# A change to a kernel

A Trainium2 kernel in Tile for eight cores. Each change is traced through the code before it is run; then its result is given, and at the end why.

## The inputs

From the reference program:

~~~python
kernel_name = 'mk_conv_attn_hybrid_d2_conv_nchw256_r4_436eb7'
~~~

The reference program's inputs, by name, type and shape, before any split over the cores:

~~~text
x: bfloat16 [16, 64, 16, 16]
L0_conv_W1: bfloat16 [64, 64]
L0_conv_b1: bfloat16 [64]
L0_conv_Wl: bfloat16 [9, 256, 128]
L0_conv_bl: bfloat16 [9, 128]
L0_conv_Wr: bfloat16 [9, 256, 128]
L0_conv_Wf: bfloat16 [128, 256]
L0_conv_bf: bfloat16 [256]
L0_conv_W2: bfloat16 [64, 64]
L0_conv_b2: bfloat16 [64]
L1_attn_W_in: bfloat16 [64, 256]
L1_attn_b_in: bfloat16 [256]
L1_attn_W_conv: bfloat16 [128, 128]
L1_attn_b_conv: bfloat16 [128]
L1_attn_A_log: bfloat16 [128, 16]
L1_attn_W_bc: bfloat16 [128, 32]
L1_attn_b_bc: bfloat16 [32]
L1_attn_W_dt: bfloat16 [128, 128]
L1_attn_b_dt: bfloat16 [128]
L1_attn_W_out: bfloat16 [128, 64]
L1_attn_b_out: bfloat16 [64]
L1_ffn_Wr: bfloat16 [64, 8]
L1_ffn_br: bfloat16 [8]
L1_ffn_ln_g: bfloat16 [8, 64]
L1_ffn_ln_b: bfloat16 [8, 64]
L1_ffn_W1: bfloat16 [8, 64, 256]
L1_ffn_b1: bfloat16 [8, 256]
L1_ffn_W2: bfloat16 [8, 256, 64]
L1_ffn_b2: bfloat16 [8, 64]
~~~

## The kernel

This version passes the check below. Parts that the changes do not touch are left out, as marked.

~~~python
import contextlib
import ml_dtypes
import numpy as np
import concourse.bass as bass
import concourse.tile as tile
from concourse import mybir
F = mybir.ActivationFunctionType
A = mybir.AluOpType
BF = mybir.dt.bfloat16
F32 = mybir.dt.float32
EDGES = [("A", "B"), ("B", "A"), ("A", "C"), ("C", "A"), ("B", "C"), ("C", "B"), ("A", "A"), ("B", "B"), ("C", "C")]
NODES = {"A": (0, 32), "B": (32, 48), "C": (48, 64)}
TYPES = "ABC"
def input_shard_spec():
    return {"x": (("core_a", "core_b", "hbm"), None, None, None)}
def const_tables():
    eye = np.eye(128, dtype=np.float32)
    M = np.zeros((128, 134), np.float32)
    mask = np.zeros((128, 134), np.float32)
    ind9 = np.zeros((128, 128), np.float32)
    for b in range(2):
        M[np.arange(64), 64 * b + np.arange(64)] = 1
# ... lines 23 to 37 left out
    diag8 = np.tile(np.eye(8, dtype=np.float32).reshape(1, 64), (128, 1))
    S = np.zeros((128, 16, 8, 16), np.float32)
# ... lines 40 to 56 left out
def kernel(tc, ins, outs):
# ... lines 58 to 68 left out
    ):
        def mm(dt=F32):
            return pmm.tile([128, 512], dt, name="mm")
        def big():
            return pbig.tile([128, 2, 256], F32, name="big")
        def W(shape, name, dt=BF):
            return wp.tile(shape, dt, name=name)
# ... lines 76 to 127 left out
        R = W([128, 2, 72], "R")
# ... lines 129 to 175 left out
        S = c3[:].rearrange("p (g m) -> p g m", g=16)
        junk = py.tile([128, 512], F32, name="yp")
        def warm(n, cols=512):
            for _ in range(n):
                nc.tensor.matmul(junk[:, 0:cols], wz[:, 0:128], wz[:, 0:cols], start=True, stop=True)
# ... lines 181 to 200 left out
        po = py.tile([128, 512], F32, name="yp")
# ... lines 202 to 235 left out
        for i, (src, dst) in enumerate(EDGES):
            lo, hi = NODES[dst]
            m = 128 + 2 * TYPES.index(src)
            for j in range(2):
                nc.tensor.matmul(
                    ov[:, :, lo:hi], wl[:, i, j, :],
                    hf[:, j, m : m + 2].unsqueeze(2).broadcast_to([128, 2, hi - lo]),
                    start=False, stop=(i == 8 and j == 1),
                )
        pw2 = mm(BF)
        nc.tensor.transpose(pw2[:, 0:128], w2bd[:], ident)
        w2T = W([128, 128], "w2T")
        nc.vector.tensor_copy(w2T[:], pw2[:, 0:128])
        orl = W([128, 128], "orl")
        nc.scalar.activation(orl[:], po[:, 0:128], F.Relu, scale=1.0 / 3)
        pT2 = mm(BF)
        nc.tensor.transpose(pT2[:, 0:128], win[:, 0:128], ident)
        winT = W([128, 128], "winT")
# ... lines 254 to 257 left out
        w2c = W([128, 128], "w2c")
        nc.scalar.copy(w2c[:], pw2c[:, 0:128])
        of = W([128, 256], "of")
        nc.vector.tensor_copy(of[:], pf[:, 0, :])
        b2bc = b2col[:, 0:1].broadcast_to([128, 256])
        nc.tensor.matmul(pxcv, cent, x[:], start=True, stop=False)
        nc.tensor.matmul(pxcv, cent, b2bc, start=False, stop=False)
        nc.tensor.matmul(pxcv, w2c[:], of[:], start=False, stop=True)
        pT = mm(BF)
        nc.tensor.transpose(pT[:, 0:32], vec[:], ident[0:32, 0:32])
        vt = W([128, 32], "vt", F32)
# ... lines 269 to 274 left out
        for b in range(2):
            r = slice(64 * b, 64 * b + 64)
            nc.vector.tensor_copy(wfu[r, b, :], pwf[r, 0:128])
            nc.gpsimd.tensor_copy(wing[r, b, :], win[r, 128:256])
        sq = W([128, 256], "sq")
        nc.scalar.activation(sq[:], pxcv, F.Square)
# ... lines 281 to 285 left out
        nc.vector.tensor_add(bfu[:, 0:1], pwf[:, 128:129], vt[:, 18:19])
        nc.vector.tensor_scalar(bfu[:, 1:2], bfu[:, 0:1], -1.0, None, A.mult)
        warm(1)
        pvv = big()
# ... lines 290 to 293 left out
        lr = W([128, 2, 256], "lr", F32)
        nc.scalar.activation(lr[:, 0, :], pvv[:, 0, :], F.Ln, bias=epsb[:])
        nc.scalar.activation(lr[:, 0, :], lr[:, 0, :], F.Exp, scale=-0.5)
        nc.tensor.matmul(pvv[:, 1, :], bd, sq[:], start=True, stop=True)
        tch = W([128, 256], "tch")
        pt = py.tile([128, 512], F32, name="yp")
# ... lines 300 to 304 left out
        wbr = W([128, 2, 8, 16], "wbr")
        nc.gpsimd.tensor_copy(wbr[:], wbc[:].rearrange("p (k n) -> p k n", k=2).unsqueeze(2).broadcast_to([128, 2, 8, 16]))
        w1a = W([128, 8, 256], "w1a")
        nc.gpsimd.memset(w1a[64:128], 0.0)
        xas = [W([128, 256], f"xa{b}") for b in range(2)]
        for b in range(2):
            nc.gpsimd.memset(xas[b][64:128, :], 0.0)
            nc.gpsimd.memset(xas[b][64:65, :], 1.0)
        nvt = W([128, 32], "nvt", F32)
        xc = W([128, 2, 256], "xc")
# ... lines 315 to 323 left out
        def sigmoid(src, nbias, shape, name):
            e = sp.tile(shape, F32, name=name)
            nc.scalar.activation(e[:], src, F.Exp, bias=nbias, scale=-1.0)
            nc.scalar.activation(e[:], e[:], F.Ln, bias=1.0)
            nc.scalar.activation(e[:], e[:], F.Exp, scale=-1.0)
            return e
        def front_a(b):
            if b == 0:
                z = W([128, 256], "z0", F32)
                nc.vector.tensor_mul(z[:], pz0[:, 0, :], lr[:, 0, :])
            else:
                pz = big()
                nc.tensor.matmul(pz[:, 0, :], wfu[:, b, :], xl[:], start=True, stop=True)
                z = pz[:, 0, :]
            e = sigmoid(z[:] if b == 0 else z, bfu[:, 1:2], [128, 256], "sg")
            yield
            nc.vector.scalar_tensor_tensor(xc[:, b, :], z[:] if b == 0 else z, bfu[:, 0:1], e[:], A.add, A.mult)
        def front_b(b):
            pdt, pbc = big(), big()
            nc.tensor.matmul(pdt[:, 0, :], wdt[:], xc[:, b, :], start=True, stop=True)
            if b == 0:
                pdt2 = py.tile([128, 512], F32, name="yp")
# ... lines 346 to 348 left out
            e2 = sp.tile([128, 256], F32, name="sp")
            nc.scalar.activation(e2[:], pdt[:, 0, :], F.Exp, bias=vt[:, 19:20])
            nc.scalar.activation(e2[:], e2[:], F.Ln, bias=1.0)
            m30 = sp.tile([128, 256], F32, name="m30")
            if b == 0:
                for k in range(2):
                    nc.scalar.activation(bcs[b][k][:], pbc[:, k, :], F.Identity, bias=vt[:, 20 + k : 21 + k])
                nc.scalar.copy(tch[:], pt[:, 0:256])
                nc.vector.tensor_scalar(m30[:], pdt2[:, 0:256], vt[:, 19:20], 30.0, A.add, A.max)
                nc.vector.memset(dt[:, b, 0:1], 1e30)
                nc.vector.tensor_tensor(dt[:, b, 1:256], e2[:, 1:256], m30[:, 1:256], A.min)
                nc.vector.scalar_tensor_tensor(u[:, b, 0:1], e2[:, 0:1], m30[:, 0:1], xc[:, b, 0:1], A.min, A.mult)
                nc.vector.tensor_mul(u[:, b, 1:256], dt[:, b, 1:256], xc[:, b, 1:256])
            else:
                nc.scalar.activation(m30[:], pdt[:, 0, :], F.Relu, bias=b30[:])
                for k in range(2):
                    nc.scalar.activation(bcs[b][k][:], pbc[:, k, :], F.Identity, bias=vt[:, 20 + k : 21 + k])
                yield
                nc.vector.scalar_tensor_tensor(dt[:, b, :], m30[:], 30.0, e2[:], A.add, A.min)
                yield
                nc.vector.tensor_mul(u[:, b, :], dt[:, b, :], xc[:, b, :])
            for gi in range(4 if b == 0 else 0, 16):
                nc.sync.dma_start(out=uss[b][:, gi, :], in_=u[8 * gi : 8 * gi + 8, b, :].unsqueeze(1).broadcast_to([8, 16, 256]))
            if b == 1:
                yield
                nc.vector.memset(dt[:, b, 0:1], 1e30)
        def gates_a():
            pgt = big()
            for b in range(2):
                nc.tensor.matmul(pgt[:, b, :], wing[:, b, :], xl[:], start=True, stop=True)
            e = sigmoid(pgt[:], nvt[:, 17:18], [128, 2, 256], "sgg")
            yield
            nc.vector.scalar_tensor_tensor(gate[:], pgt[:], vt[:, 17:18], e[:], A.add, A.mult)
        def prep_a():
            pl = mm(BF)
            nc.tensor.transpose(pl[0:64, 0:16], lgb[:], ident[0:16, 0:16])
            nc.vector.tensor_scalar(lgbT[:, 0:8], pl[0:64, 0:8], (1.0 + 1e-5) ** -0.5, None, A.mult)
            nc.vector.tensor_copy(lgbT[:, 8:16], pl[0:64, 8:16])
            nc.vector.tensor_scalar(nvt[:], vt[:], -1.0, None, A.mult)
            nc.vector.tensor_scalar(aneg[:], aneg[:], -1.0, None, A.mult)
            nc.vector.tensor_scalar(b30[:], vt[:, 19:20], -30.0, None, A.add)
        def prep_w1(es):
            for e in es:
                nc.vector.tensor_scalar(w1a[0:64, e, :], w1f[:, e, :], lgbT[:, e : e + 1], None, A.mult)
        def prep_b():
            zb = W([64, 8, 8], "zb")
            nc.gpsimd.tensor_mul(zb[:], diag8[0:64, :].rearrange("p (e k) -> p e k", e=8), lgbT[:, 8:16].unsqueeze(2).broadcast_to([64, 8, 8]))
            pr = mm()
            c64 = cent[0:64, 0:64]
            nc.tensor.matmul(pr[0:64, 0:8], c64, wrt[:], start=True, stop=True)
            nc.tensor.matmul(pr[64:128, 0:8], c64, wrt[:], start=True, stop=True)
            nc.tensor.matmul(pr[:, 8:16], ones[:, 0:128], brr[:], start=True, stop=True)
            pwT = mm(BF)
            nc.tensor.transpose(pwT[0:64, 0:128], wout[:], ident)
            nc.scalar.copy(R[0:64, 0, 64:72], pr[0:64, 0:8])
            nc.scalar.copy(R[64:128, 1, 64:72], pr[64:128, 0:8])
            nc.scalar.copy(brb[:], pr[:, 8:16])
            nc.scalar.copy(woT[:, 0:128], pwT[0:64, 0:128])
            yield
            pbb = mm()
            nc.tensor.matmul(pbb[0:8, 0:256], ident[0:8, 0:8], b1f[:], start=True, stop=False)
            for e in range(8):
                nc.tensor.matmul(pbb[0:8, 0:256], zb[:, e, :], w1f[:, e, :], start=False, stop=(e == 7))
            b1e = W([8, 256], "b1e")
            nc.scalar.copy(b1e[:], pbb[0:8, 0:256])
            nc.sync.dma_start(out=w1a[64:65, :, :], in_=b1e[:])
            yield
            pwo = mm()
            nc.tensor.matmul(pwo[:, 0:8], woT[:, 0:128], R[0:64, 0, 64:72], start=True, stop=True)
            nc.tensor.matmul(pwo[0:1, 8:16], woT[:, 128:129], R[0:64, 0, 64:72], start=True, stop=True)
            nc.scalar.copy(wo[:, 64:72], pwo[:, 0:8])
            nc.scalar.copy(bo[:, 64:72], pwo[0:1, 8:16])
            yield
        mines = [W([128, 256], f"mine{b}") for b in range(2)]
        nc.gpsimd.tensor_copy(R[0:64, 0, 0:64], ident[0:64, 0:64])
        nc.gpsimd.tensor_copy(R[64:128, 1, 0:64], ident[64:128, 64:128])
        nc.gpsimd.tensor_copy(wo[:, 0:64], wout[:])
        yps, a_, bb_ = {}, {}, {}
        fl = lambda t: t[:].rearrange("p k t -> p (k t)")
        four = lambda t: fl(t).rearrange("p (g t) -> p g t", g=4)
        POOL_BB = (3, 6, 8, 12, 14)
        a1 = W([128, 2, 16, 128], "a1", F32)
# ... lines 431 to 434 left out
        def split(s):
            return (s - 8) // 4, 4 * (s % 4)
        def decay(s):
            b, c = divmod(s, 8)
            pa = big()
            for k in (0, 1, 0, 1) if s > 1 else (0, 1):
                nc.tensor.matmul(pa[:, k, :], S[:, 2 * c + k, :], dt[:, b, :], start=True, stop=True)
            if b == 0:
                a_[s] = ap_.tile([128, 2, 256], F32, name="a")
            for k in range(2):
                gi = 2 * c + k
                sc = aneg[:, gi : gi + 1]
                if b == 0:
                    nc.scalar.activation(a_[s][:, k, :], pa[:, k, :], F.Exp, scale=sc)
                else:
                    nc.scalar.activation(a1[:, :, gi, :], pa[:, k, :].rearrange("p (h t) -> p h t", h=2), F.Exp, scale=sc)
        def drive(s):
            b, c = divmod(s, 8)
            bb = cp.tile([128, 2, 256], BF, name="bb", bufs=6)
            eng = nc.gpsimd if s in POOL_BB else nc.vector
            if s < 2:
                brep = bcs[b][0][:].unsqueeze(1).broadcast_to([128, 2, 256])
                pu = mm()[:].rearrange("p (k t) -> p k t", k=2)
                for k in range(2):
                    nc.tensor.matmul(pu[:, k, :], S[:, 2 * c + k, :], u[:, b, :], start=True, stop=True)
                for k in (0, 1) if s == 0 else (slice(0, 2),):
                    nc.vector.tensor_mul(bb[:, k], pu[:, k], brep[:, k])
            elif b == 0:
                brep = bcs[b][0][:].unsqueeze(1).broadcast_to([128, 2, 256])
                eng.tensor_mul(bb[:], uss[b][:, 2 * c : 2 * c + 2, :], brep)
            else:
                h, g0 = split(s)
                brep = bcs[b][0][:, tss[h]].unsqueeze(1).broadcast_to([128, 4, 128])
                eng.tensor_mul(four(bb), uss[b][:, g0 : g0 + 4, tss[h]], brep)
            bb_[s] = bb
        hs = {}
        def scan(s):
            bb = fl(bb_.pop(s))
            op = nc.vector.tensor_tensor_scan
            if s < 8:
                h = cp.tile([128, 2, 256], BF, name="h")
                a = fl(a_.pop(s))
                for r in (slice(0, 256), slice(256, 512)) if s == 0 else (slice(0, 512),):
                    op(fl(h)[:, r], a[:, r], bb[:, r], 0.0, A.mult, A.add)
                hs[s] = h[:]
                return
            half, g0 = split(s)
            h = h1[:, g0 : g0 + 4, :] if half == 0 else four(cp.tile([128, 2, 256], BF, name="h"))
            op(h.rearrange("p g t -> p (g t)"), a1[:, half, g0 : g0 + 4, :].rearrange("p g t -> p (g t)"), bb, 0.0, A.mult, A.add)
            hs[s] = h
        def carry_a():
            nc.gpsimd.tensor_copy(a0[:], a1[:, 1, :, 0])
            nc.gpsimd.memset(a1[:, 1, :, 0], 0.0)
        def carry_b(lo, hi):
            nc.vector.tensor_mul(cy[:, lo:hi], a0[:, lo:hi], h1[:, lo:hi, 127])
        def carry_c(s):
            h, g0 = split(s)
            c0 = four(bb_[s])[:, :, 0]
            nc.vector.tensor_add(c0, c0, cy[:, g0 : g0 + 4])
        hcs = {}
        def read(s):
            b, c = divmod(s, 8)
            hc = cp.tile([128, 2, 256], BF, name="hc", bufs=6)
            eng = nc.vector if s == 15 else nc.gpsimd
            if b == 0:
                eng.tensor_mul(hc[:], hs.pop(s), bcs[b][1][:].unsqueeze(1).broadcast_to([128, 2, 256]))
            else:
                h, g0 = split(s)
                eng.tensor_mul(four(hc), hs.pop(s), bcs[b][1][:, tss[h]].unsqueeze(1).broadcast_to([128, 4, 128]))
            hcs[s] = hc
        def gather(s):
            hc = hcs.pop(s)
            if s < 8:
                key, g0, n, w = 0, 2 * s, 2, 256
                src = hc[:]
            else:
                h, g0 = split(s)
                key, n, w, src = 1 + h, 4, 128, four(hc)
            if g0 == 0:
                yps[key] = py.tile([128, 512], F32, name="yp")
            for k in range(n):
                gi = g0 + k
                nc.tensor.matmul(yps[key][:, 0:w], Ez[:, 120 - 8 * gi : 248 - 8 * gi], src[:, k, :], start=(gi == 0), stop=(gi == 15))
        eps = 1e-5
        eps2 = W([128, 1], "eps2", F32)
        nc.gpsimd.memset(eps2[:], eps * eps / (1.0 + eps))
        mh = W([128, 2], "mh", F32)
        nc.gpsimd.memset(mh[:], -0.5)
        epk = W([128, 2], "epk", F32)
        nc.gpsimd.memset(epk[:, 0:1], eps * eps / (1.0 + eps))
        nc.gpsimd.memset(epk[:, 1:2], eps)
        def warm2(n):
            for _ in range(n):
                t = big()
                nc.tensor.matmul(t[:].rearrange("p k t -> p (k t)"), wz[:, 0:128], wz[:], start=True, stop=True)
        b8 = lambda t: t.unsqueeze(2).broadcast_to([128, 2, 8])
        class Ffn:
            def __init__(self, b):
                self.b, self.r = b, slice(64 * b, 64 * b + 64)
                self.phs, self.hes, self.pyes, self.pes = {}, {}, {}, {}
            def head(self):
                self.p2 = mm()[:, 0:144].rearrange("p (i d) -> p i d", i=2)
                for i in range(2):
                    nc.tensor.matmul(self.p2[:, i, :], tch[:, tss[i]], R[:, self.b, :], start=(i == 0), stop=False)
                    nc.tensor.matmul(self.p2[:, i, :], ones[:, 0:128], bo[:], start=False, stop=False)
            def tokens(self):
                yg = sp.tile([128, 256], BF, name="yg")
                nc.vector.tensor_mul(yg[:], yps[self.b][:, 0:256], gate[:, self.b, :])
                for i in range(2):
                    nc.tensor.matmul(self.p2[:, i, :], yg[:, tss[i]], wo[:], start=False, stop=(i == 1))
            def stats(self):
                s6 = sp.tile([128, 2, 6], F32, name="s6")
                self.mv2 = sp.tile([128, 2, 2], F32, name="mv2")
                for i in range(2):
                    nc.vector.bn_stats(s6[:, i, :], self.p2[:, i, 0:64])
                for i in range(2):
                    nc.vector.bn_aggr(self.mv2[:, i, :], s6[:, i, :])
                self.rs = sp.tile([128, 2, 2], F32, name="rs")
                var = self.mv2[:, :, 1]
                if self.b == 0:
                    nc.scalar.activation(self.rs[:, 0, :], var, F.Ln, bias=eps2[:])
                    nc.scalar.activation(self.rs[:, 1, :], var, F.Ln, bias=epsb[:])
                    nc.scalar.activation(self.rs[:], self.rs[:], F.Exp, scale=-0.5)
                    nc.scalar.preload_act_table_set("gelu_and_others")
                else:
                    vv = sp.tile([128, 2, 2], F32, name="vv")
                    nc.vector.tensor_tensor(vv[:], var.unsqueeze(1).broadcast_to([128, 2, 2]), epk[:].unsqueeze(2).broadcast_to([128, 2, 2]), A.add)
                    for k in range(2):
                        nc.gpsimd.tensor_tensor(self.rs[:, k, :], vv[:, k, :], mh[:], A.pow)
            def prenorm(self):
                self.nmr = sp.tile([128, 2], F32, name="nmr")
                nc.vector.scalar_tensor_tensor(self.nmr[:], self.mv2[:, :, 0], -1.0, self.rs[:, 0, :], A.mult, A.mult)
            def norm(self):
                xt = sp.tile([128, 2, 64], BF, name="xt")
                px = pbig.tile([128, 1024], BF, name="big")
                mv2, rs, p2 = self.mv2, self.rs, self.p2
                xa = xas[self.b]
                nmr = self.nmr
                for i in range(2):
                    if self.b == 0:
                        nc.scalar.activation(xt[:, i, :], p2[:, i, 0:64], F.Identity, bias=nmr[:, i : i + 1], scale=rs[:, 0, i : i + 1])
                    else:
                        nc.vector.tensor_scalar(xt[:, i, :], p2[:, i, 0:64], mv2[:, i, 0:1], rs[:, 0, i : i + 1], A.subtract, A.mult)
                    nc.tensor.transpose(px[0:64, tss[i]], xt[:, i, :], ident)
                self.tb = sp.tile([128, 2, 64], BF, name="tb")
                nc.scalar.copy(self.tb[:], p2[:, :, 0:64])
                if self.b == 0:
                    nc.scalar.copy(xa[0:64, :], px[0:64, 0:256])
                else:
                    nc.vector.tensor_copy(xa[0:64, :], px[0:64, 0:256])
            def route(self):
                self.lg = sp.tile([128, 2, 8], F32, name="lg")
                self.m8 = sp.tile([128, 2, 8], F32, name="m8")
                for i in range(2):
                    nc.vector.scalar_tensor_tensor(self.lg[:, i, :], self.p2[:, i, 64:72], self.rs[:, 1, i : i + 1], brb[:], A.mult, A.add)
                for i in range(2):
                    nc.vector.max(self.m8[:, i, :], self.lg[:, i, :])
                self.df = sp.tile([128, 2], F32, name="df")
                nc.vector.tensor_sub(self.df[:], self.m8[:, :, 0], self.m8[:, :, 1])
                self.wt = sp.tile([128, 2, 8], F32, name="wt")
                self.wa = sp.tile([128, 2, 8], F32, name="wa")
                nc.vector.tensor_tensor(self.wa[:], self.lg[:], b8(self.m8[:, :, 1]), A.is_ge)
                nc.vector.tensor_tensor(self.wt[:], self.lg[:], b8(self.m8[:, :, 0]), A.is_ge)
            def tanh(self):
                self.th = sp.tile([128, 2], F32, name="th")
                nc.scalar.activation(self.th[:], self.df[:], F.Tanh, scale=0.5)
            def w2(self):
                self.w2s = sp.tile([128, 2], F32, name="w2s")
                nc.scalar.activation(self.w2s[:], self.th[:], F.Copy, bias=0.5, scale=-0.5)
            def weights(self):
                wt, wa = self.wt, self.wa
                self.wtb = wtb = sp.tile([128, 2, 8], BF, name="wtb")
                self.wT = sp.tile([8, 256], BF, name="wT")
                nc.vector.tensor_mul(wa[:], wa[:], b8(self.w2s[:]))
                nc.vector.tensor_mul(wt[:], wt[:], b8(self.th[:]))
                nc.vector.tensor_add(wtb[:], wt[:], wa[:])
                nc.vector.tensor_add(wt[:], wt[:], wa[:])
            def weights_t(self):
                pwt = pbig.tile([128, 1024], BF, name="big") if self.b == 0 else pmm.tile([128, 1024], BF, name="mm")
                for i in range(2):
                    nc.tensor.transpose(pwt[0:8, tss[i]], self.wtb[:, i, :], ident)
                (nc.scalar.copy if self.b == 0 else nc.vector.tensor_copy)(self.wT[:], pwt[0:8, 0:256])
            def hidden(self, e):
                self.phs[e] = big()
                for j in (0, 1):
                    nc.tensor.matmul(self.phs[e][:, j, :], w1a[:, e, :].rearrange("p (f j) -> p j f", j=2)[:, j, :], xas[self.b][:], start=True, stop=True)
            def residual(self):
                self.pfin = mm()
                for i in range(2):
                    nc.tensor.matmul(self.pfin[self.r, tss[i]], self.tb[:, i, :], ident, start=(i == 0), stop=False)
            def gelu(self, e):
                self.hes[e] = cp.tile([128, 2, 256], BF, name="he", bufs=6)
                nc.scalar.activation(self.hes[e][:], self.phs.pop(e)[:], F.Gelu)
            def down(self, es, k):
                y = self.pyes[k] = py.tile([128, 2, 2, 64], F32, name="yp")
                for n, e in enumerate(es):
                    he = self.hes.pop(e)
                    for i in range(2):
                        for j in range(2):
                            nc.tensor.matmul(y[:, i, n, :], he[:, j, tss[i]], w2f[:, e, j, :], start=(n == 0 and i == 0 and j == 0), stop=(e == es[-1] and i == 1 and j == 1))
                    yield
            def weigh(self, es, k):
                n, e = len(es), es[0]
                self.pes[k] = cp.tile([128, 2, 2, 64], BF, name="pe", bufs=5)
                nc.vector.tensor_mul(self.pes[k][:, :, 0:n, :], self.pyes.pop(k)[:, :, 0:n, :], self.wt[:, :, e : e + n].unsqueeze(3).broadcast_to([128, 2, n, 64]))
            def total(self, es, k, last=False):
                pe = self.pes.pop(k)
                for i in range(2):
                    for m in range(len(es)):
                        nc.tensor.matmul(self.pfin[self.r, tss[i]], pe[:, i, m, :], ident, start=False, stop=(last and i == 1 and m == len(es) - 1))
            def bias(self):
                nc.tensor.matmul(self.pfin[self.r, 0:256], b2f[:], self.wT[:], start=False, stop=False)
            def done(self):
                (nc.vector.tensor_copy if self.b == 0 else nc.scalar.copy)(mines[self.b][self.r, :], self.pfin[self.r, 0:256])
        class Half:
            def __init__(self, h):
                self.h, self.t = h, tss[h]
                self.phs, self.hes, self.pyes, self.pes = {}, {}, {}, {}
            def tokens(self):
                if self.h == 0:
                    sh["p2"] = mm()
                p2 = self.p2 = sh["p2"][:, 72 * self.h : 72 * self.h + 72]
                nc.tensor.matmul(p2, tch[:, self.t], R[:, 1, :], start=True, stop=False)
                nc.tensor.matmul(p2, ones[:, 0:128], bo[:], start=False, stop=False)
                yg = sp.tile([128, 128], BF, name="ygh")
                nc.vector.tensor_mul(yg[:], yps[1 + self.h][:, 0:128], gate[:, 1, self.t])
                nc.tensor.matmul(p2, yg[:], wo[:], start=False, stop=True)
            def stats(self):
                s6 = sp.tile([128, 6], F32, name="s6h")
                self.mv2 = sp.tile([128, 2], F32, name="mv2h")
                nc.vector.bn_stats(s6[:], self.p2[:, 0:64])
                nc.vector.bn_aggr(self.mv2[:], s6[:])
                self.rs = sp.tile([128, 2], F32, name="rsh")
                vv = sp.tile([128, 2], F32, name="vvh")
                nc.vector.tensor_tensor(vv[:], self.mv2[:, 1:2].broadcast_to([128, 2]), epk[:], A.add)
                nc.gpsimd.tensor_tensor(self.rs[:], vv[:], mh[:], A.pow)
            def norm(self):
                xt = sp.tile([128, 64], BF, name="xth")
                px = pbig.tile([128, 1024], BF, name="big")
                nc.vector.tensor_scalar(xt[:], self.p2[:, 0:64], self.mv2[:, 0:1], self.rs[:, 0:1], A.subtract, A.mult)
                nc.tensor.transpose(px[0:64, 0:128], xt[:], ident)
                (nc.scalar.copy if self.h == 0 else nc.vector.tensor_copy)(xas[1][0:64, self.t], px[0:64, 0:128])
            def keep(self):
                self.tb = sp.tile([128, 64], BF, name="tbh")
                nc.scalar.copy(self.tb[:], self.p2[:, 0:64])
            def route(self):
                lg = sp.tile([128, 8], F32, name="lgh")
                m8 = sp.tile([128, 8], F32, name="m8h")
                nc.vector.scalar_tensor_tensor(lg[:], self.p2[:, 64:72], self.rs[:, 1:2], brb[:], A.mult, A.add)
                nc.vector.max(m8[:], lg[:])
                self.df = sp.tile([128, 1], F32, name="dfh")
                nc.vector.tensor_sub(self.df[:], m8[:, 0:1], m8[:, 1:2])
                self.wt = sp.tile([128, 8], F32, name="wth")
                self.wa = sp.tile([128, 8], F32, name="wah")
                nc.vector.tensor_scalar(self.wa[:], lg[:], m8[:, 1:2], None, A.is_ge)
                nc.vector.tensor_scalar(self.wt[:], lg[:], m8[:, 0:1], None, A.is_ge)
            def tanh(self):
                self.th = sp.tile([128, 1], F32, name="thh")
                nc.scalar.activation(self.th[:], self.df[:], F.Tanh, scale=0.5)
            def weights(self):
                w2s = sp.tile([128, 1], F32, name="w2h")
                nc.vector.tensor_scalar(w2s[:], self.th[:], -0.5, 0.5, A.mult, A.add)
                nc.vector.tensor_scalar(self.wa[:], self.wa[:], w2s[:], None, A.mult)
                nc.vector.scalar_tensor_tensor(self.wt[:], self.wt[:], self.th[:], self.wa[:], A.mult, A.add)
                self.wtb = sp.tile([128, 8], BF, name="wtbh")
                nc.vector.tensor_copy(self.wtb[:], self.wt[:])
            def hidden(self, p):
                t = self.phs[p] = big()
                for n in range(2):
                    for j in range(2):
                        nc.tensor.matmul(t[:, n, tss[j]], w1a[:, 2 * p + n, :].rearrange("p (f j) -> p j f", j=2)[:, j, :], xas[1][:, self.t], start=True, stop=True)
            def gelu(self, p):
                self.hes[p] = cp.tile([128, 2, 256], BF, name="he", bufs=6)
                nc.scalar.activation(self.hes[p][:], self.phs.pop(p)[:], F.Gelu)
            def down(self, ps, p):
                if p == ps[0]:
                    self.pyes[ps] = py.tile([128, 8, 64], F32, name="yp")
                y, he = self.pyes[ps], self.hes.pop(p)
                for n in range(2):
                    for j in range(2):
                        nc.tensor.matmul(y[:, 2 * (p - ps[0]) + n, :], he[:, n, tss[j]], w2f[:, 2 * p + n, j, :], start=(p == ps[0] and n == 0 and j == 0), stop=(p == ps[-1] and n == 1 and j == 1))
            def weigh(self, ps):
                n, e = 2 * len(ps), 2 * ps[0]
                self.pes[ps] = cp.tile([128, 4, 64], BF, name="peh", bufs=5)
                nc.vector.tensor_mul(self.pes[ps][:, 0:n, :], self.pyes.pop(ps)[:, 0:n, :], self.wt[:, e : e + n].unsqueeze(2).broadcast_to([128, n, 64]))
            def residual(self):
                if self.h == 0:
                    sh["pfin"] = mm()
                nc.tensor.matmul(sh["pfin"][64:128, self.t], self.tb[:], ident, start=(self.h == 0), stop=False)
            def total(self, ps, last=False):
                pe = self.pes.pop(ps)
                n = 2 * len(ps)
                for m in range(n):
                    nc.tensor.matmul(sh["pfin"][64:128, self.t], pe[:, m, :], ident, start=False, stop=(last and m == n - 1))
        sh = {}
        def warm3(n):
            for _ in range(n):
                nc.tensor.matmul(sh["p2"][:, 256:512], wz[:, 0:128], wz[:, 0:256], start=True, stop=True)
        def bias1(halves):
            pwt = pmm.tile([128, 1024], BF, name="mm")
            for f in halves:
                nc.tensor.transpose(pwt[0:8, f.t], f.wtb[:], ident)
            wT = sp.tile([8, 256], BF, name="wT")
            nc.vector.tensor_copy(wT[:], pwt[0:8, 0:256])
            nc.tensor.matmul(sh["pfin"][64:128, 0:256], b2f[:], wT[:], start=False, stop=False)
        def finish(gn):
            for _ in gn:
                pass
        fa = [front_a(0), front_a(1)]
        fb = [front_b(0), front_b(1)]
        ga, pb = gates_a(), prep_b()
        next(fa[0])
        prep_a()
        nc.scalar.activation(lr[:, 1, :], pvv[:, 1, :], F.Ln, bias=epsb[:])
        nc.scalar.activation(lr[:, 1, :], lr[:, 1, :], F.Exp, scale=-0.5)
        nc.gpsimd.tensor_mul(xl[:], xcb[:], lr[:, 1, :])
        next(pb)
        warm(4)
        prep_w1(range(0, 3))
        finish(fa[0])
        prep_w1(range(3, 8))
        finish(fb[0])
        warm(2)
        decay(0)
        drive(0)
        decay(1)
        next(fa[1])
        warm(2)
        scan(0)
        drive(1)
        decay(2)
        f0, fh = Ffn(0), [Half(0), Half(1)]
        p, q_ = fh
        def fill(s):
            if s == 0:
                finish(fa[1])
                decay(3)
                next(pb)
            elif s == 1:
                next(fb[1])
                decay(4)
                next(pb)
            elif s == 2:
                next(fb[1])
                decay(5)
            elif s == 3:
                finish(fb[1])
                decay(6)
            elif s == 4:
                decay(7)
                next(ga)
            elif s == 5:
                decay(8)
            elif s == 6:
                decay(9)
                decay(10)
                finish(ga)
            elif s in (7, 8):
                decay(2 * s - 3)
                decay(2 * s - 2)
            elif s == 9:
                decay(15)
                carry_a()
                f0.head()
                drive(10)
                f0.tokens()
                drive(11)
            elif s == 10:
                f0.prenorm()
                f0.route()
                carry_b(0, 12)
                warm2(10)
                f0.norm()
                carry_c(12)
                f0.hidden(0)
                f0.hidden(1)
                f0.residual()
                f0.gelu(0)
                f0.tanh()
                f0.w2()
                f0.hidden(2)
            elif s == 11:
                carry_b(12, 16)
                carry_c(13)
                drive(15)
                f0.gelu(1)
                f0.hidden(3)
                d0 = f0.down((0, 1), 0)
                next(d0)
                next(d0)
                f0.gelu(2)
                gather(10)
                gather(11)
            elif s == 12:
                carry_c(14)
                f0.hidden(4)
                f0.gelu(3)
                f0.hidden(5)
                d0 = f0.down((2, 3), 1)
                next(d0)
                next(d0)
                f0.gelu(4)
                f0.hidden(6)
                f0.gelu(5)
                f0.hidden(7)
                f0.gelu(6)
                f0.gelu(7)
        for s in range(16):
            if 0 < s < 8 and 2 < s + 1 < 8 and s + 1 not in POOL_BB:
                drive(s + 1)
            if s == 0:
                drive(2)
            elif s == 3:
                next(fb[1])
            elif s == 9:
                drive(9)
                drive(13)
            if s == 14:
                p.tokens()
                carry_c(15)
            if s == 15:
                p.stats()
            if s == 10:
                f0.stats()
            if s:
                scan(s)
            if s + 2 in POOL_BB:
                drive(s + 2)
            read(s)
            if s >= 9 and s not in (12, 13):
                gather(s - 2)
            fill(s)
            if 2 <= s < 9:
                gather(s - 2)
            if s == 9:
                warm2(2)
        warm3(4)
        gather(14)
        warm3(2)
        gather(15)
        pairs = [(0, 1), (2, 3), (4, 5), (6, 7)]
        p.norm()
        q_.tokens()
        p.keep()
        f0.weights()
        p.hidden(0)
        p.hidden(1)
        p.gelu(0)
        f0.weigh(pairs[0], 0)
        f0.weights_t()
        p.gelu(1)
        finish(f0.down(pairs[2], 2))
        q_.stats()
        f0.total(pairs[0], 0)
        p.hidden(2)
        p.gelu(2)
        p.route()
        q_.norm()
        p.tanh()
        p.hidden(3)
        p.gelu(3)
        q_.hidden(0)
        q_.keep()
        f0.weigh(pairs[1], 1)
        finish(f0.down(pairs[3], 3))
        f0.total(pairs[1], 1)
        f0.bias()
        q_.hidden(1)
        q_.gelu(0)
        f0.weigh(pairs[2], 2)
        q_.route()
        q_.tanh()
        f0.weigh(pairs[3], 3)
        f0.total(pairs[2], 2)
        q_.hidden(2)
        q_.gelu(1)
        p.weights()
        q_.weights()
        f0.total(pairs[3], 3, True)
        f0.done()
        L, H, H2, H3 = (0, 1), (2, 3), (2,), (3,)
        p.residual()
        p.down(L, 0)
        p.down(L, 1)
        q_.residual()
        q_.hidden(3)
        q_.gelu(2)
        p.weigh(L)
        p.down(H, 2)
        p.down(H, 3)
        bias1(fh)
        q_.gelu(3)
        p.weigh(H)
        p.total(L)
        q_.down(L, 0)
        q_.down(L, 1)
        p.total(H)
        q_.weigh(L)
        q_.down(H2, 2)
        q_.total(L)
        q_.weigh(H2)
        q_.down(H3, 3)
        q_.total(H2)
        q_.weigh(H3)
        q_.total(H3, True)
        nc.scalar.copy(mines[1][64:128, :], sh["pfin"][64:128, 0:256])
        ordered.close()
        every = [W([128, 8, 256], f"every{b}") for b in range(2)]
        ov = out[:].rearrange("(r b) c h w -> b c r (h w)", r=8)
        for b in range(2):
            r = slice(64 * b, 64 * b + 64)
            with tc.collective(replica_groups=[list(range(8))], shared_outs=[every[b][r]], sems=1) as cc:
                (recv,) = cc.sems
                inc = cc.remote_dma_broadcast_einops(every[b][r], mines[b][r, :], remote_sem=recv, repeat="R p f -> S p R f")
                cc.wait_inc(recv, inc, acquire=[every[b][r]])
            nc.sync.dma_start(out=ov[b], in_=every[b][r])
~~~

## The check

Each version is built for the chip and then run in the instruction-level simulator with its race detector on. The run must end, and the outputs must be finite and agree with the reference within bounds. A version can fail by a data race, a semaphore race, a deadlock, NaN or inf, wrong values, a read of memory that it has not written, or a refusal by the build. The simulator fills memory that was never written with NaN and refuses most reads of bytes that still belong to an earlier tile. Tile gives a tile its slot at its first write; tiles of one tag take their slots in the order in which the code first writes them, while other ready work may be reordered; a deadlock over slots is found when the kernel is built.

## Change 1, to the kernel above

~~~diff
--- before.py
+++ after.py
@@ -605,15 +605,15 @@
                 wt, wa = self.wt, self.wa
                 self.wtb = wtb = sp.tile([128, 2, 8], BF, name="wtb")
                 self.wT = sp.tile([8, 256], BF, name="wT")
-                nc.vector.tensor_mul(wa[:], wa[:], b8(self.w2s[:]))
-                nc.vector.tensor_mul(wt[:], wt[:], b8(self.th[:]))
-                nc.vector.tensor_add(wtb[:], wt[:], wa[:])
-                nc.vector.tensor_add(wt[:], wt[:], wa[:])
+                nc.gpsimd.tensor_mul(wa[:], wa[:], b8(self.w2s[:]))
+                nc.gpsimd.tensor_mul(wt[:], wt[:], b8(self.th[:]))
+                nc.gpsimd.tensor_add(wt[:], wt[:], wa[:])
+                nc.gpsimd.tensor_copy(wtb[:], wt[:])
             def weights_t(self):
                 pwt = pbig.tile([128, 1024], BF, name="big") if self.b == 0 else pmm.tile([128, 1024], BF, name="mm")
                 for i in range(2):
                     nc.tensor.transpose(pwt[0:8, tss[i]], self.wtb[:, i, :], ident)
-                (nc.scalar.copy if self.b == 0 else nc.vector.tensor_copy)(self.wT[:], pwt[0:8, 0:256])
+                nc.vector.tensor_copy(self.wT[:], pwt[0:8, 0:256])
             def hidden(self, e):
                 self.phs[e] = big()
                 for j in (0, 1):
@@ -663,7 +663,9 @@
                 s6 = sp.tile([128, 6], F32, name="s6h")
                 self.mv2 = sp.tile([128, 2], F32, name="mv2h")
                 nc.vector.bn_stats(s6[:], self.p2[:, 0:64])
+                yield
                 nc.vector.bn_aggr(self.mv2[:], s6[:])
+                yield
                 self.rs = sp.tile([128, 2], F32, name="rsh")
                 vv = sp.tile([128, 2], F32, name="vvh")
                 nc.vector.tensor_tensor(vv[:], self.mv2[:, 1:2].broadcast_to([128, 2]), epk[:], A.add)
@@ -673,6 +675,7 @@
                 px = pbig.tile([128, 1024], BF, name="big")
                 nc.vector.tensor_scalar(xt[:], self.p2[:, 0:64], self.mv2[:, 0:1], self.rs[:, 0:1], A.subtract, A.mult)
                 nc.tensor.transpose(px[0:64, 0:128], xt[:], ident)
+                yield
                 (nc.scalar.copy if self.h == 0 else nc.vector.tensor_copy)(xas[1][0:64, self.t], px[0:64, 0:128])
             def keep(self):
                 self.tb = sp.tile([128, 64], BF, name="tbh")
@@ -693,11 +696,13 @@
                 nc.scalar.activation(self.th[:], self.df[:], F.Tanh, scale=0.5)
             def weights(self):
                 w2s = sp.tile([128, 1], F32, name="w2h")
-                nc.vector.tensor_scalar(w2s[:], self.th[:], -0.5, 0.5, A.mult, A.add)
-                nc.vector.tensor_scalar(self.wa[:], self.wa[:], w2s[:], None, A.mult)
-                nc.vector.scalar_tensor_tensor(self.wt[:], self.wt[:], self.th[:], self.wa[:], A.mult, A.add)
+                g8 = lambda v: v[:].broadcast_to([128, 8])
+                nc.gpsimd.tensor_scalar(w2s[:], self.th[:], -0.5, 0.5, A.mult, A.add)
+                nc.gpsimd.tensor_mul(self.wt[:], self.wt[:], g8(self.th))
+                nc.gpsimd.tensor_mul(self.wa[:], self.wa[:], g8(w2s))
+                nc.gpsimd.tensor_add(self.wt[:], self.wt[:], self.wa[:])
                 self.wtb = sp.tile([128, 8], BF, name="wtbh")
-                nc.vector.tensor_copy(self.wtb[:], self.wt[:])
+                nc.gpsimd.tensor_copy(self.wtb[:], self.wt[:])
             def hidden(self, p):
                 t = self.phs[p] = big()
                 for n in range(2):
@@ -816,7 +821,6 @@
             elif s == 11:
                 carry_b(12, 16)
                 carry_c(13)
-                drive(15)
                 f0.gelu(1)
                 f0.hidden(3)
                 d0 = f0.down((0, 1), 0)
@@ -826,7 +830,6 @@
                 gather(10)
                 gather(11)
             elif s == 12:
-                carry_c(14)
                 f0.hidden(4)
                 f0.gelu(3)
                 f0.hidden(5)
@@ -851,16 +854,23 @@
                 drive(13)
             if s == 14:
                 p.tokens()
+                carry_c(14)
+            if s == 15:
+                ps = p.stats()
+                next(ps)
+                drive(15)
+                next(ps)
                 carry_c(15)
-            if s == 15:
-                p.stats()
+                finish(ps)
             if s == 10:
                 f0.stats()
             if s:
                 scan(s)
-            if s + 2 in POOL_BB:
+            if s + 2 in POOL_BB and s != 12:
                 drive(s + 2)
             read(s)
+            if s == 10:
+                drive(14)
             if s >= 9 and s not in (12, 13):
                 gather(s - 2)
             fill(s)
@@ -873,66 +883,68 @@
         warm3(2)
         gather(15)
         pairs = [(0, 1), (2, 3), (4, 5), (6, 7)]
-        p.norm()
+        finish(p.norm())
         q_.tokens()
+        f0.weights()
         p.keep()
-        f0.weights()
         p.hidden(0)
         p.hidden(1)
         p.gelu(0)
+        p.gelu(1)
+        finish(q_.stats())
+        p.hidden(2)
+        p.hidden(3)
+        p.route()
+        p.gelu(2)
+        p.tanh()
+        p.gelu(3)
+        nb = q_.norm()
+        next(nb)
         f0.weigh(pairs[0], 0)
-        f0.weights_t()
-        p.gelu(1)
+        finish(nb)
+        p.weights()
+        q_.hidden(0)
+        q_.hidden(1)
         finish(f0.down(pairs[2], 2))
-        q_.stats()
-        f0.total(pairs[0], 0)
-        p.hidden(2)
-        p.gelu(2)
-        p.route()
-        q_.norm()
-        p.tanh()
-        p.hidden(3)
-        p.gelu(3)
-        q_.hidden(0)
         q_.keep()
-        f0.weigh(pairs[1], 1)
-        finish(f0.down(pairs[3], 3))
-        f0.total(pairs[1], 1)
-        f0.bias()
-        q_.hidden(1)
         q_.gelu(0)
-        f0.weigh(pairs[2], 2)
         q_.route()
         q_.tanh()
+        f0.weigh(pairs[1], 1)
+        q_.weights()
+        q_.gelu(1)
+        finish(f0.down(pairs[3], 3))
+        f0.total(pairs[0], 0)
+        f0.weights_t()
+        f0.weigh(pairs[2], 2)
+        f0.bias()
+        f0.total(pairs[1], 1)
         f0.weigh(pairs[3], 3)
-        f0.total(pairs[2], 2)
         q_.hidden(2)
-        q_.gelu(1)
-        p.weights()
-        q_.weights()
-        f0.total(pairs[3], 3, True)
-        f0.done()
         L, H, H2, H3 = (0, 1), (2, 3), (2,), (3,)
-        p.residual()
         p.down(L, 0)
         p.down(L, 1)
-        q_.residual()
+        f0.total(pairs[2], 2)
+        f0.total(pairs[3], 3, True)
+        q_.gelu(2)
         q_.hidden(3)
-        q_.gelu(2)
+        q_.gelu(3)
         p.weigh(L)
+        f0.done()
         p.down(H, 2)
         p.down(H, 3)
-        bias1(fh)
-        q_.gelu(3)
+        p.residual()
+        q_.residual()
+        p.total(L)
         p.weigh(H)
-        p.total(L)
         q_.down(L, 0)
         q_.down(L, 1)
+        bias1(fh)
+        q_.weigh(L)
         p.total(H)
-        q_.weigh(L)
         q_.down(H2, 2)
+        q_.weigh(H2)
         q_.total(L)
-        q_.weigh(H2)
         q_.down(H3, 3)
         q_.total(H2)
         q_.weigh(H3)
~~~

### Trace

1. Hunks in order.
 - `Ffn.weights`: four ops move from VectorE to GpSimd. The bf16 `wtb` becomes a copy of `wt`.
 - `weights_t`: the `wT` evacuation is always on VectorE.
 - `Half.stats` and `Half.norm` become generators (two yields, one yield).
 - `Half.weights`: GpSimd ops on `w2h`, `wth`, `wah`, `wtbh`.
 - `fill(11)` loses `drive(15)`; `fill(12)` loses `carry_c(14)`.
 - Main loop: `carry_c(14)` at s=14; `drive(15)` and `carry_c(15)` inside p's stats at s=15; `drive(14)` at s=10 after `read(10)`.
 - Tail: a new interleaving of `f0`, `p`, `q_`, touching tags `big`, `mm`, `yp`, `he`, `pe`, `peh`.

2. GpSimd legality. `wa`, `wt`, `w2s`, `th`, `wtb` are all `sp` tiles, hence SBUF; the Trainium skill's PSUM page forbids GpSimd only on PSUM operands. `g8(self.th)` broadcasts [128,1] to [128,8]. The arithmetic is the same: wt·th + wa·w2s. `f0.th` and `f0.w2s` are written in `fill(10)`, before `f0.weights()`. Half's `w2s` is written by `tensor_scalar` before `g8(w2s)` reads it. These operands hold.

3. Generators: is any left undriven? `p.stats` gets `next`, `next`, `finish(ps)`. `finish(q_.stats())`, `finish(p.norm())`, and `nb` with `next` then `finish(nb)` cover the rest. `p.rs` is therefore written before `p.norm` and `p.route`. Every body runs to its end.

4. Scan inputs. `split(14)` gives half 1, g0=8, and `split(15)` gives g0=12. `carry_b(0,12)` at s=10 and `carry_b(12,16)` at s=11 write `cy`, before `carry_c(14)` at s=14 and `carry_c(15)` at s=15. `drive(14)` at s=10 creates `bb_[14]`; `s != 12` stops a second one. `drive(15)` precedes `carry_c(15)`, which precedes `scan(15)`. First-write order of `bb` is now 9, 13, 10, 11, 12, 14, 15; after `read(10)` the live tiles are 13, 11, 12, 14, well below six. Values and slots agree here.

5. Gathers are unmoved: `yps[1]` is complete by `fill(11)` and `yps[2]` after `gather(15)`, before `q_.tokens()`. No stale read comes from this.

6. PSUM accumulation. `f0.pfin` is started in `f0.residual()`; totals 0, bias, 1, 2, 3 all accumulate before `f0.done()`. For `sh["pfin"]`, `p.residual()` (start=True) and `q_.residual()` (start=False, disjoint columns) now precede `p.total(L)`, while `bias1(fh)` comes later, still after the start. By the Trainium skill's PSUM page only the first matmul clears the bank's bits, so the second half overwrites its own columns and later terms add. The sums are right.

7. Tag `mm`: f0.p2, f0.pfin, sh.p2, sh.pfin, then `pwt` in `bias1`. `q_.route` and `q_.keep` finish sh.p2, and `f0.done()` precedes `p.residual()`. Two slots suffice. Tag `yp`: `weigh(0)` before down 2, `weigh(1)` before down 3, weighs 2 and 3 before `p.down(L,0)`; the live count does not grow.

8. Tag `he`, declared `bufs=6`. Before the change, f0 tiles 4 to 7 are live on entering the tail; `p.gelu(0)` and `p.gelu(1)` make six, then `finish(f0.down(pairs[2], 2))` frees two before `p.gelu(2)`. After the change, `p.gelu(0)`, `p.gelu(1)`, `p.gelu(2)`, `p.gelu(3)` all precede `finish(f0.down(pairs[2], 2))`. At `p.gelu(2)` the live set is f0 4,5,6,7 and p 0,1, so this is a seventh tile. It must wait for f0's he4, whose readers are matmuls written later. Again, `q_.gelu(0)` precedes `f0.down(pairs[3], 3)` with f0 6,7 and p 0 to 3 live: another seventh.

9. Does that waiting close into a cycle? `p.gelu(2)` waits for down 2. PE work written before down 2 is `p.hidden(2)`, `p.hidden(3)`, the transpose in `q_.norm`, `q_.hidden(0)`, `q_.hidden(1)`. Each `hidden` takes a `big` slot, and p's hidden 2 and 3 keep theirs until `p.gelu(2)` and `p.gelu(3)`. `px` of `q_.norm` is released by its VectorE copy, which needs no blocked gelu. `q_.hidden(0)` keeps a slot until `q_.gelu(0)`. So `q_.hidden(1)` is a fourth simultaneous `big` tile.

10. How many `big` slots can exist? PSUM has 8 banks and each of these tiles takes one. `f0.pfin` is live until `f0.done()` while `sh.p2` is in use, so in code order `mm` needs two. From `gather(12)` at s=14, `yps[2]` (until `q_.tokens`), pye 0 and pye 1 are live, so in code order `yp` needs three. That leaves at most three for `big`. The pool declarations are in left-out lines, so this is a bound under code order, not a read count.

11. With three `big` slots and each engine's stream kept in code order, the cycle is: `q_.hidden(1)` on PE waits for p's hidden 2 to be read; that read, `p.gelu(2)`, waits for an `he` slot; the slot waits for `f0.down(pairs[2], 2)`, which stands behind `q_.hidden(1)` on PE. The two blocked scalar gelus cannot help, since q's gelu comes later in the tag.

12. Can the scheduler escape? `f0.down(pairs[2], 2)` reads he4 and he5, written in `fill(12)`, and takes a `yp` slot freed by `q_.tokens` or `f0.weigh(pairs[0], 0)`; neither needs `p.gelu(2)`. If ready work may pass the blocked `q_.hidden(1)`, down 2 is hoisted and all proceeds. The code ends with `ordered.close()`, so some ordering context covers this whole body; its opening is left out, and the hand-placed yields suit a kept code order. Which of the two applies is not settled by printed lines.

13. Second excess, `q_.gelu(0)`: PE after down 2 goes straight to down 3, whose `yp` slot is freed by earlier VectorE weighs. VectorE's `q_.route` needs no q gelu. This one only waits, in either regime.

14. Weighing. Arithmetic, initialisation and engine legality all close. The only open fault is the `he` overcommitment of step 8, which the earlier order fitted exactly into six. It becomes a slot deadlock at build if code order is kept per engine, and merely a stall otherwise. Given `ordered`, a deadlock is forecast with moderate confidence.

Verdict before the run: it deadlocks (chance of passing: 42 in 100).

### Result

The version deadlocked.

~~~text
concourse.bass_interp.DeadlockException: Deadlock detected!
Tile he_1023 (needed by I-1024, InstActivation from kernel.py::713) is waiting for a slot of tag 'he' (without tag= or offset=, a tile's tag is its name) of pool 'c' (bufs=6); all of that tag's slots are held by he_896, he_901, he_906, he_908, he_991, he_993.
Tile big_1048 (needed by I-1049, InstMatmult from kernel.py::710) is waiting for a slot of tag 'big' (without tag= or offset=, a tile's tag is its name) of pool 'big' (bufs=3); all of that tag's slots are held by big_1003, big_1008, big_1043.
If the tiles on a line above must be live at the same time, raise bufs= for their tag or give some of them another tag.
Core 0, ins I-1026, InstActivation from kernel.py::696 deadlocked waiting for instruction I-1024, InstActivation from kernel.py::713 to start in instruction I-1026
Core 0, ins I-1028, InstActivation from kernel.py::713 deadlocked waiting for instruction I-1024, InstActivation from kernel.py::713 to start in instruction I-1028
Core 0, ins I-1028, InstActivation from kernel.py::713 deadlocked waiting for instruction I-1026, InstActivation from kernel.py::696 to start in instruction I-1028
Core 0, ins I-1037, InstTensorScalarPtr from kernel.py::700 deadlocked waiting for instruction I-1026, InstActivation from kernel.py::696 to complete in instruction I-1037
Core 0, ins I-1038, InstTensorTensor from kernel.py::701 deadlocked waiting for instruction I-1026, InstActivation from kernel.py::696 to complete in instruction I-1038
Core 0, ins I-1038, InstTensorTensor from kernel.py::701 deadlocked waiting for instruction I-1037, InstTensorScalarPtr from kernel.py::700 to start in instruction I-1038
Core 0, ins I-1039, InstTensorTensor from kernel.py::702 deadlocked waiting for instruction I-1037, InstTensorScalarPtr from kernel.py::700 to complete in instruction I-1039
[cut]
~~~

## Trying a fix

Steps 8 to 11 found it: he_1023 is the tile of `p.gelu(2)` (I-1024), the seventh against six; big_1048 is that of `q_.hidden(1)` (I-1049). The cure tried puts down 2 before `p.gelu(2)`. Step 13's excess is mended alike: down 3 goes before `q_.gelu(0)`.

~~~diff
--- before.py
+++ after.py
@@ -895,4 +895,5 @@
         p.hidden(2)
         p.hidden(3)
+        finish(f0.down(pairs[2], 2))
         p.route()
         p.gelu(2)
@@ -906,5 +907,5 @@
         q_.hidden(0)
         q_.hidden(1)
-        finish(f0.down(pairs[2], 2))
+        finish(f0.down(pairs[3], 3))
         q_.keep()
         q_.gelu(0)
@@ -914,5 +915,4 @@
         q_.weights()
         q_.gelu(1)
-        finish(f0.down(pairs[3], 3))
         f0.total(pairs[0], 0)
         f0.weights_t()
~~~

Down 2 frees two `he` slots before `p.gelu(2)` and `p.gelu(3)`, and down 3 frees two before q's first gelus, so six suffice in code order. Down 2's `yp` slot comes from `q_.tokens()`, down 3's from `f0.weigh(pairs[0], 0)`, both written earlier. With the reported three `big` slots, `q_.hidden(1)` follows `p.gelu(2)`. The remaining risk is a fault hidden so far, in the pools `sp` and `mm`, whose declarations are not printed, or among the later hunks. Chance of passing: 85 in 100.

The patched version passed the check.

The run confirms that the two moves close the build's deadlock; the patched version was not run on a chip. The patch cures the fault and keeps the engine moves. It gives up p's third and fourth gelus being written ahead of down 2, and q's first two gelus being written ahead of down 3. Moving down 3 was not tested alone, and step 13 had found only a wait there. The forecast's `yp` hand-overs also rest on a left-out slot count.

## Why change 1 failed

The deciding rule comes from the message: when all of a tag's slots are held, a tile's first write waits until a holder is released, and ScalarE work stands behind the blocked write in code order, with GpSimd work waiting for that ScalarE work in turn. For TensorE the same order is concluded: down 2 needs no tag reported full, yet f0's tiles were still held. The old order put down 2 before `p.gelu(2)` and down 3 before `q_.gelu(0)`, so six `he` slots sufficed.

On a chip. The build stops while the instructions are being ordered, so no program exists and nothing reaches a chip.

The trace in hindsight. Steps 8 to 11 decided it. The message confirms three `big` slots, which step 10 only bounded from code order, and it settles step 12's doubt: the blocked matmul was not passed. Step 12 is wrong in a detail that the argument does not need: the code does not end with `ordered.close()`, since the broadcasts and the stores to `ov` follow it.

Step 13 was not put to the test. The failing build stopped earlier, and the patched version moves down 3 ahead of `q_.gelu(0)`. The printed order supports the step: down 3 is the next TensorE work after down 2, the weigh of pair 0, which frees a `yp` slot, is written before it, and no VectorE work up to that weigh needs `q_.gelu(0)` or the `q_.tanh()` behind it.

To carry over. When a reorder moves producers of a tag ahead of the consumer that frees its slots, count live tiles against `bufs`, then, where code order is kept per engine, check whether that consumer is written behind work on its own engine that cannot run before the blocked write, whether because it needs another full tag, as here, or because it needs data of the blocked write or of work that stands behind that write.
